# A change to a kernel

A Trainium2 kernel in raw Bass. Each change is traced through the code before it is run; then its result is given, and at the end why.

## The inputs

The reference program's inputs, by name, type and shape:

~~~text
x: float32 [8, 100, 512]
ctx_2048: float32 [8, 361, 512]
L0_attn_proj_in_w: float32 [512, 512]
L0_attn_proj_in_b: float32 [512]
L0_attn_proj_out_w: float32 [512, 512]
L0_attn_proj_out_b: float32 [512]
L0_attn_A: float32 [512, 16]
L0_attn_B_w: float32 [16, 512]
L0_attn_C_w: float32 [512, 16]
L0_attn_D_param: float32 [512]
L0_xattn_ln_w: float32 [512]
L0_xattn_ln_b: float32 [512]
L0_xattn_wq: float32 [2048, 512]
L0_xattn_wq_scale: float32 []
L0_xattn_q_in_scale: float32 [512]
L0_xattn_wqx: float32 [2048, 512]
L0_xattn_wqx_scale: float32 []
L0_xattn_qx_in_scale: float32 [512]
L0_xattn_wk: float32 [1024, 512]
L0_xattn_wk_scale: float32 []
L0_xattn_k_in_scale: float32 [512]
L0_xattn_wv: float32 [1024, 512]
L0_xattn_wv_scale: float32 []
L0_xattn_v_in_scale: float32 [512]
L0_xattn_w_kv_x: float32 [2048, 512]
L0_xattn_qln_w: float32 [128]
L0_xattn_qln_b: float32 [128]
L0_xattn_kln_w: float32 [128]
L0_xattn_kln_b: float32 [128]
L0_xattn_qxln_w: float32 [128]
L0_xattn_qxln_b: float32 [128]
L0_xattn_kxln_w: float32 [128]
L0_xattn_kxln_b: float32 [128]
L0_xattn_wproj: float32 [512, 4096]
L0_xattn_proj_w_scale: float32 []
L0_xattn_proj_in_scale: float32 []
L0_xattn_proj_smooth: float32 [4096]
L0_ffn_w1: float32 [2048, 512]
L0_ffn_b1: float32 [2048]
L0_ffn_w2: float32 [512, 2048]
L0_ffn_b2: float32 [512]
L1_attn_wq: float32 [512, 3072]
L1_attn_wkv_a: float32 [512, 192]
L1_attn_wkv_b: float32 [128, 4096]
L1_attn_wo: float32 [2048, 512]
L1_xattn_q_w: float32 [512, 512]
L1_xattn_q_b: float32 [512]
L1_xattn_k_w: float32 [512, 512]
L1_xattn_k_b: float32 [512]
L1_xattn_v_w: float32 [512, 512]
L1_xattn_v_b: float32 [512]
L1_xattn_k_img_w: float32 [512, 512]
L1_xattn_k_img_b: float32 [512]
L1_xattn_v_img_w: float32 [512, 512]
L1_xattn_v_img_b: float32 [512]
L1_xattn_o_w: float32 [512, 512]
L1_xattn_o_b: float32 [512]
L1_xattn_norm_q_w: float32 [512]
L1_xattn_norm_k_w: float32 [512]
L1_xattn_norm_k_img_w: float32 [512]
L1_ffn_w_gate_up: float32 [4096, 512]
L1_ffn_w_proj: float32 [512, 2048]
~~~

## The kernel

This version passes the check below. Parts that the changes do not touch are left out, as marked.

~~~python
import numpy as np
import concourse.bass as bass
from concourse import mybir
from contextlib import ExitStack
F32 = mybir.dt.float32
BF16 = mybir.dt.bfloat16
F32R = mybir.dt.float32r
I16 = mybir.dt.int16
ACT = mybir.ActivationFunctionType
ALU = mybir.AluOpType
AX_X = mybir.AxisListType.X
P = 128
B, T, D = 8, 100, 512
N = B * T
C = D // P
HALF = N // 2
TC = 361
S = 16
# ... lines 19 to 42 left out
def layer_norm(nc, core, tag, src, dst, eps, affine=None, fetch=None):
    QUARTER = N // 4
    with ExitStack() as ctx:
# ... lines 46 to 48 left out
        spare = ctx.enter_context(nc.sbuf_tensor(f"{tag}_spare", [P, 1], F32))
# ... lines 50 to 88 left out
        def _(dve):
            for i, tok in enumerate(quarters):
                dve.wait_ge(mean_ready, i + 1)
                dve.tensor_tensor(cen[:, :, tok], src[:, :, tok], spread(mean_ps[i]), ALU.subtract).then_inc(cen_ready, 1)
            for i, tok in enumerate(quarters):
                dve.wait_ge(std_ready, i + 1)
                dve.reciprocal(std[:, tok], std[:, tok]).then_inc(inv_ready, 1)
# ... lines 96 to 98 left out
def load_stage(nc, core, a):
    loaded = core.sem("loaded")
    with ExitStack() as ctx:
        block = ctx.enter_context(nc.Block())
        @block.sync
        def _(sp):
            sp.dma_start(core.X[:, :, :], a["x"]).then_inc(loaded, 16)
# ... lines 106 to 117 left out
def mixer_stage(nc, core, a):
    X = core.X
    with ExitStack() as ctx:
        def sb(name, shape, dt=F32):
            return ctx.enter_context(nc.sbuf_tensor(f"mix_{name}", shape, dt))
        w_in, w_out = sb("w_in", [P, C, D]), sb("w_out", [P, C, D])
# ... lines 124 to 146 left out
        def cols(h):
# ... lines 148 to 151 left out
        def _(sp):
            sp.dma_start(w_in[:, :, :], a["mix_w_in"]).then_inc(sem["w_in_in"], 16)
# ... lines 154 to 210 left out
        def _(act):
# ... lines 212 to 217 left out
            for h in range(2):
                act.wait_ge(sem["delta_mm"], h + 1)
                act.activation(d_abs[:, cols(h)], core.bank[4 + h][:, 0:HALF], ACT.Abs).then_inc(sem["delta_act"], 1)
# ... lines 221 to 225 left out
        def _(dve):
# ... lines 227 to 240 left out
            for h in range(2):
                dve.wait_ge(sem["delta_mm"], h + 1)
                dve.scalar_tensor_tensor(delta[:, cols(h)], core.bank[4 + h][:, 0:HALF], 0.0, d_abs[:, cols(h)],
                                         ALU.max, ALU.add).then_inc(sem["delta_ready"], 1)
            dve.wait_ge(sem["delta_ready"], 2)
            for n, (l, h) in enumerate(lag_groups):
# ... lines 247 to 251 left out
                dve.tensor_tensor(by_batch(to)[:, :, 0:m], by_batch(core.bank[n % 4][:, 0:HALF])[:, :, 0:m],
                                  by_batch(delta[:, cols(h)])[:, :, 0:m], ALU.mult).then_inc(sem["prod_ready"], 1)
            for h in range(2):
                dve.wait_ge(sem["state_mm"], h + 1)
                dve.tensor_copy(state[:, cols(h)], core.bank[4 + h][0:S, 0:HALF]).then_inc(sem["state_ready"], 1)
            for n, (c, h) in enumerate(groups):
                dve.wait_ge(sem["y_mm"], n + 1)
                dve.scalar_tensor_tensor(y[:, c, cols(h)], xp[:, c, cols(h)], core.param("D_param", c),
                                         core.bank[n % 4][:, 0:HALF], ALU.mult, ALU.add).then_inc(sem["y_ready"], 1)
            for n, (c, h) in enumerate(groups):
# ... lines 262 to 264 left out
                dve.scalar_tensor_tensor(res[:, n % 4, :], core.bank[n % 4][:, 0:HALF], core.param("proj_out_b", c),
                                         X[:, c, cols(h)], ALU.add, ALU.add).then_inc(sem["out_res"], 1)
        @block.gpsimd
        def _(pool):
            for n, (l, h) in enumerate(lag_groups):
# ... lines 270 to 275 left out
                out = by_batch(acc[:, cols(h)])[:, :, l * LAGS:T]
                pool.tensor_tensor(out, out, by_batch(prod[:, n % 4, :])[:, :, 0:m],
                                   ALU.add).then_inc(sem["acc_ready"], 1)
            for n, (c, h) in enumerate(groups):
                pool.wait_ge(sem["out_res"], n + 1)
                pool.tensor_tensor(X[:, c, cols(h)], X[:, c, cols(h)], res[:, n % 4, :],
                                   ALU.add).then_inc(sem["out_ready"], 1)
G = 8
KINDS = ("q_in", "k_in", "v_in", "qx_in")
KIND_COLS = (256, 128, 128, 256)
GW = sum(KIND_COLS)
# ... lines 287 to 291 left out
def quantise_inputs(nc, core, lno, xq):
    with ExitStack() as ctx:
        def sb(name, shape, dt=F32):
            return ctx.enter_context(nc.sbuf_tensor(f"qi_{name}", shape, dt))
# ... lines 296 to 298 left out
        S_ = {n: core.sem(f"qi_{n}") for n in ("recip_done", "scaled", "clip_done", "exponent", "magic", "summed", "rounded")}
# ... lines 300 to 310 left out
        def _(dve):
            for n, kind in enumerate(KINDS):
                dve.reciprocal(rscale[:, n, :], core.params[:, PARAM_AT[kind]:PARAM_AT[kind] + C]).then_inc(
                    S_["recip_done"], 1)
            for n in range(4):
# ... lines 316 to 326 left out
                dve.tensor_tensor(total[:, r], y[:, r], m[:, r], ALU.add).then_inc(S_["summed"], 1)
        @block.gpsimd
        def _(pool):
            for n in range(4):
                pool.wait_ge(S_["summed"], n + 1)
                pool.tensor_tensor(xq[:, n], total[:, n % 2], m[:, n % 2], ALU.subtract).then_inc(S_["rounded"], 1)
def quantised_attention_stage(nc, core, a):
    X, psum, ctxT = core.X, core.psum, core.ctx
    with ExitStack() as outer:
        xq = outer.enter_context(nc.sbuf_tensor("qa_xq", [P, 4, C, N], BF16))
        w_raw = outer.enter_context(nc.sbuf_tensor("qa_w_raw", [P, C, GW], F32))
        with ExitStack() as ctx:
            lno = ctx.enter_context(nc.sbuf_tensor("qa_lno", [P, C, N], F32))
            ctx_in, w0_in = nc.alloc_semaphore("context_in"), nc.alloc_semaphore("qa_w0_in")
            def fetch_context(sp):
                sp.dma_start(w_raw[:, :, :], a["qa_w"][0]).then_inc(w0_in, 16)
                for b in range(B):
                    sp.dma_start(ctxT[:, :, b * TC:(b + 1) * TC], a["context"][b]).then_inc(ctx_in, 16)
            layer_norm(nc, core, "ln_in", X, lno, 1e-5, ("ln_w", "ln_b"), fetch=fetch_context)
# ... lines 346 to 348 left out
        grouped_attention(nc, core, a, xq, w_raw, ctx_in, w0_in)
        core.held += [ctx_in, w0_in]
        core.release()
def grouped_attention(nc, core, a, xq, w_raw, ctx_in, w0_in):
    X, psum, ctxT = core.X, core.psum, core.ctx
    R2 = TILES[2][1]
    with ExitStack() as ctx:
        def sb(name, shape, dt=F32):
            return ctx.enter_context(nc.sbuf_tensor(f"qa_{name}", shape, dt))
# ... lines 358 to 364 stand in the diff
        st, mv, sd, nmr = sb("st", [P, 8, 6]), sb("mv", [P, 8, 2]), sb("sd", [P, 8]), sb("nmr", [P, 3])
        wsc, wsc2 = sb("wsc", [P, 5]), sb("wsc2", [P, 5])
        out_scale, spare = sb("out_scale", [P, 1]), sb("spare", [P, 1])
        mx, nm, sums, rsum = sb("mx", [T, 4]), sb("nm", [T, 4]), sb("sums", [T, 4]), sb("rsum", [T, 4])
        prob = sb("prob", [T, 2, TC + T])
# ... lines 370 to 379 stand in the diff
            "pt_out_act", "pt_out_dve", "o_mm", "o_read", "y_clip", "y_exp", "y_magic", "y_sum",
            "catq_ready", "proj_mm", "proj_out")}
        def pairs(engine, step):
            for s in range(2):
                for b in range(B):
                    step(s, s, b, B * s + b)
            with engine.Fori(1, G // 2) as pair:
                for s in range(2):
                    for b in range(B):
                        step(pair * 2 + s, s, b, pair * (2 * B) + (B * s + b))
        def early(n, than):
            return isinstance(n, int) and n < than
# ... lines 392 to 420 stand in the diff
            ident = core.ident
            def project_tokens(g, s, b, n):
                if b == 0:
                    pe.wait_ge(S_["w_lo"], g * C + C)
                if not early(n, 1):
                    pe.wait_ge(S_["tok_nrm"], n)
                at = 0
                for kind, width in enumerate(KIND_COLS):
                    for part in range(3):
                        for k in range(C):
                            mm = pe.matmul(psum[0:T, 2 + at // 512, at % 512:at % 512 + width],
                                           xq[:, kind, k, b * T:(b + 1) * T], w3[:, s, part, k, at:at + width],
                                           start=(part == 0 and k == 0), stop=(part == 2 and k == C - 1))
                    at += width
                mm.then_inc(S_["tok_mm"], 1)
            def project_context(g, s, b, n):
                if b == 0:
                    pe.wait_ge(S_["kv_in"], g * 16 + 16)
                if early(n, 1):
# ... lines 440 to 442 left out
                for i, (t0, rows) in enumerate(TILES):
                    for k in range(C):
                        mm = pe.matmul(psum[0:rows, i // 2, (i % 2) * 256:(i % 2) * 256 + 256],
                                       ctxT[:, k, b * TC + t0:b * TC + t0 + rows], kv_raw[:, s, k, :],
                                       start=(k == 0), stop=(k == C - 1))
                mm.then_inc(S_["ctx_mm"], 1)
# ... lines 449 to 457 left out
            def scores(n):
                pe.wait_ge(S_["tt_out"], n + 1)
                pe.wait_ge(S_["tx_out"], n + 1)
                if not early(n, 1):
# ... lines 462 to 466 left out
            def turn_probs(n):
                pe.wait_ge(S_["prob_ready"], n + 1)
                for i, (t0, rows) in enumerate(TILES):
                    for h in range(2):
                        at = (2 * i + h) % 4
                        pe.transpose(psum[0:rows, 6 + i // 2, at * T:(at + 1) * T],
# ... lines 473 to 477 left out
            def weigh_values(b, n):
                pe.wait_ge(S_["pt_out_act"], n + 1)
                pe.wait_ge(S_["pt_out_dve"], n + 1)
                pe.matmul(psum[:, 6, 0:2 * T], v[:, b % 2, :], pT[0:T, 6:8, :], start=True, stop=True)
                for i, (t0, rows) in enumerate(TILES):
# ... lines 483 to 499 stand in the diff
                    project_context(g, s, b, n)
                project_tokens(g, s, b, n)
                if not early(n, 1):
                    scores(n - 1)
# ... lines 504 to 521 stand in the diff
                act.wait_ge(S_["tx_mm"], n + 1)
                act.activation(kxT[:, :], psum[:, 5, 0:TC], ACT.Identity, scale=core.param("kxln_w"),
                               bias=core.param("kxln_b")).then_inc(S_["tx_out"], 1)
                act.wait_ge(S_["tt_mm"], n + 1)
                act.activation(qT[:, 0:2, :], psum[:, 7, 0:2 * T].rearrange("p (h t) -> p h t", t=T), ACT.Identity,
# ... lines 527 to 544 left out
            def step(g, s, b, n):
                if not early(n, 1):
# ... lines 547 to 560 left out
            turned_out(G * B - 1)
            exps(G * B - 1)
            probs_out(G * B - 1)
        @block.vector
        def _(dve):
            def split_w(g, slot, k):
                u = g * C + k
                if k == 0:
                    if early(g, 1):
                        dve.wait_ge(w0_in, 16)
                    else:
                        dve.wait_ge(S_["w_in"], g * 16)
                at = 0
                for kind, width in zip(KINDS, KIND_COLS):
                    last = dve.tensor_scalar(w_raw[:, k, at:at + width], w_raw[:, k, at:at + width],
                                             core.param(kind, k), None, ALU.mult)
                    at += width
                last.then_inc(S_["w_scaled"], 1)
                dve.wait_ge(S_["w_scaled"], u + 1)
                dve.tensor_copy(w3[:, slot, 0, k, :], w_raw[:, k, :]).then_inc(S_["w_hi"], 1)
                dve.wait_ge(S_["w_hi"], u + 1)
                dve.tensor_tensor(w_raw[:, k, :], w_raw[:, k, :], w3[:, slot, 0, k, :], ALU.subtract).then_inc(
# ... lines 583 to 601 stand in the diff
                for i, (bank, c0) in enumerate(token_at):
                    dve.bn_stats(st[0:T, 3 + i, :], psum[0:T, bank, c0:c0 + P]).then_inc(S_["tok_st"], 1)
                dve.wait_ge(S_["tok_st"], n * 5 + 5)
                dve.tensor_scalar(v[:, b % 2, :], psum[0:T, 2, 384:512], core.param("wv_scale")[0:T], None, ALU.mult)
                for i in range(5):
                    last = dve.bn_aggr(mv[0:T, 3 + i, :], st[0:T, 3 + i, :])
                last.then_inc(S_["tok_mv"], 1)
            def context_stats(n):
                dve.wait_ge(S_["ctx_mm"], n + 1)
# ... lines 611 to 619 left out
            def normalise_heads(n):
                dve.wait_ge(S_["sd_ready"], n + 1)
                dve.reciprocal(sd[:, :], sd[:, :]).then_inc(S_["recip_done"], 1)
# ... lines 623 to 627 left out
                for i, (bank, c0) in enumerate(token_at):
                    last = dve.tensor_scalar(nrm_t[:, i, :], psum[0:T, bank, c0:c0 + P], mv[0:T, 3 + i, 0:1],
                                             sd[0:T, 3 + i:4 + i], ALU.subtract, ALU.mult)
# ... lines 631 to 637 left out
            def normalise_probs(n):
                dve.wait_ge(S_["exp_done"], n + 1)
                dve.reciprocal(rsum[:, :], sums[:, :]).then_inc(S_["rsum_ready"], 1)
# ... lines 641 to 649 left out
                dve.tensor_copy(pT[0:T, 6:8, :], psum[0:T, 7, 2 * T:4 * T].rearrange("p (i t) -> p i t", t=T)).then_inc(
                    S_["pt_out_dve"], 1)
            def quantise(g, s, b, n):
                if b == 0:
                    dve.wait_ge(S_["rsm_ready"], g + 1)
                dve.wait_ge(S_["o_mm"], n + 1)
                dve.tensor_tensor(yf[:, :, :], psum[:, 6, 0:4 * T].rearrange("p (j t) -> p j t", t=T),
                                  rsm[:, s, :].unsqueeze(2).broadcast_to([P, 4, T]), ALU.mult).then_inc(S_["o_read"], 1)
                dve.wait_ge(S_["o_read"], n + 1)
                dve.tensor_scalar(yb[:, :, :], yf[:, :, :], FP8_MAX, -FP8_MAX, ALU.min, ALU.max).then_inc(S_["y_clip"], 1)
                dve.wait_ge(S_["y_clip"], n + 1)
                dve.tensor_scalar(ym[:, :, :].bitcast(I16), yb[:, :, :].bitcast(I16), EXPONENT_BITS, None,
                                  ALU.bitwise_and).then_inc(S_["y_exp"], 1)
# ... lines 663 to 673 stand in the diff
                token_stats(b, n)
                if not early(n, 1):
                    maxima(n - 1)
                if not early(n, 1):
                    normalise_probs(n - 1)
                context_stats(n)
                if not early(n, 1):
# ... lines 681 to 694 stand in the diff
            for i, name in enumerate(names):
                dve.tensor_copy(wsc[:, i:i + 1], core.param(name)).then_inc(S_["scales"], 1)
            dve.wait_ge(S_["scales"], 5)
            dve.tensor_tensor(wsc2[:, :], wsc[:, :], wsc[:, :], ALU.mult).then_inc(S_["scales"], 1)
            dve.tensor_tensor(out_scale[:, :], core.param("proj_in_scale"), core.param("proj_w_scale"),
                              ALU.mult).then_inc(S_["scales"], 1)
            dve.memset(mv[:, :, :], 0.0).then_inc(S_["scales"], 1)
            dve.wait_ge(S_["scales"], 8)
            pairs(dve, step)
            last = G * B - 1
# ... lines 705 to 743 stand in the diff
FC = F // P
def split_activations(nc, core, tag, parts):
    with ExitStack() as ctx:
        hi = core.sem(f"{tag}_hi")
        block = ctx.enter_context(nc.Block())
        @block.scalar
        def _(act):
            for c in range(C):
                act.activation(parts[:, 0, c, :], core.X[:, c, :], ACT.Copy).then_inc(hi, 1)
        @block.vector
        def _(dve):
            for c in range(C):
                dve.wait_ge(hi, c + 1)
                dve.tensor_tensor(parts[:, 1, c, :], core.X[:, c, :], parts[:, 0, c, :], ALU.subtract)
# ... lines 758 to 763 left out
def split_and_measure(nc, core, parts, raws, raw_in, half):
    with ExitStack() as ctx:
        def sb(name, shape, dt=F32):
            return ctx.enter_context(nc.sbuf_tensor(f"tf_{name}", shape, dt))
# ... lines 768 to 770 left out
        S_ = {n: core.sem(f"tf_{n}") for n in (
            "hi", "mag_ready", "totalled", "all_sum", "scale_ready")}
        block = ctx.enter_context(nc.Block())
        @block.scalar
        def _(act):
            for c in range(C):
                act.activation(parts[:, 0, c, :], core.X[:, c, :], ACT.Copy).then_inc(S_["hi"], 1)
# ... lines 778 to 794 left out
        def _(dve):
            for c in range(C):
                dve.wait_ge(S_["hi"], c + 1)
                dve.tensor_tensor(parts[:, 1, c, :], core.X[:, c, :], parts[:, 0, c, :], ALU.subtract)
            n = 0
            for i, raw in enumerate(raws):
# ... lines 801 to 804 left out
                dve.tensor_scalar(scale[:, i:i + 1], core.bank[i][:, 0:1], 1.0 / (D * F), 1e-8, ALU.mult,
# ... lines 806 to 809 left out
def ternary_feed_forward(nc, core, parts, raws, half):
    X, psum = core.X, core.psum
    LEAD = 3
    with ExitStack() as ctx:
        def sb(name, shape, dt=F32):
            return ctx.enter_context(nc.sbuf_tensor(f"tff_{name}", shape, dt))
        w_up, w_down = sb("w_up", [P, C, F], F32R), sb("w_down", [P, FC, D], F32R)
        low_up, low_down = sb("low_up", [P, C, P], BF16), sb("low_down", [P, D], BF16)
        hid = sb("hid", [P, 2, HALF])
        h2 = sb("h2", [P, 2, 2, HALF], F32R)
        S_ = {n: core.sem(f"tff_{n}") for n in (
            "low_ready", "w_ready", "h_mm", "hid_ready", "hi_ready", "h2_ready", "y_all", "y_out")}
# ... lines 822 to 829 left out
        def cols(j):
            return slice(j * P, (j + 1) * P) if isinstance(j, int) else bass.ds(j * P, P)
        def at(t, j):
            return t[:, j] if isinstance(j, int) else t[:, bass.ds(j, 1)].rearrange("p j o -> p (j o)")
        block = ctx.enter_context(nc.Block())
        @block.tensor
        def _(pe):
            def hidden(half_at, j):
                if half_at == 0:
                    pe.wait_ge(S_["w_ready"], j + 1)
                for k in range(C):
                    for part in range(2):
                        mm = pe.matmul(psum[:, 4 + j % 2, 0:HALF], w_up[:, k, j * P:(j + 1) * P],
                                       parts[:, part, k, half_at * HALF:(half_at + 1) * HALF],
                                       start=(part == 0 and k == 0), stop=(part == 1 and k == C - 1))
                mm.then_inc(S_["h_mm"], 1)
            def down(half_at, j):
                pe.wait_ge(S_["h2_ready"], half_at * FC + j + 1)
                for c in range(C):
                    for part in range(2):
# ... lines 850 to 873 left out
        def _(dve):
            def ternary(j):
# ... lines 876 to 878 left out
                dve.tensor_scalar(low_down[:, :], at(raws[1], j), half[:, 3:4], None, ALU.is_lt).then_inc(S_["low_ready"], 1)
# ... lines 880 to 882 left out
                dve.scalar_tensor_tensor(at(w_down, j), at(raws[1], j), half[:, 2:3], low_down[:, :],
                                         ALU.is_gt, ALU.subtract).then_inc(S_["w_ready"], 1)
            for j in range(LEAD):
                ternary(j)
            for half_at in range(2):
                def chunk(j, m, r, ahead):
                    dve.wait_ge(S_["hi_ready"], m + 1)
                    dve.tensor_tensor(h2[:, r, 1, :], hid[:, r, :], h2[:, r, 0, :], ALU.subtract).then_inc(S_["h2_ready"], 1)
# ... lines 891 to 895 left out
                for c in range(C):
                    dve.scalar_tensor_tensor(X[:, c, tok], psum[:, c, 0:HALF], core.param("b2", c), X[:, c, tok],
                                             ALU.add, ALU.add).then_inc(S_["y_out"], 1)
# ... lines 899 to 908 left out
def gated_feed_forward(nc, core, parts, w, w_in):
    X, psum = core.X, core.psum
    with ExitStack() as ctx:
        def sb(name, shape, dt=F32):
            return ctx.enter_context(nc.sbuf_tensor(f"gf_{name}", shape, dt))
# ... lines 914 to 918 left out
        S_ = {n: core.sem(f"gf_{n}") for n in (
            "zeroed", "h_mm", "gate_ready", "hid_ready", "hi_ready", "h2_ready",
            "y_all", "y_out", "sq_ready", "ssq_ready", "ssq_mm", "rms_ready", "inv_ready", "scaled_ready")}
        block = ctx.enter_context(nc.Block())
        @block.tensor
        def _(pe):
            def hidden(half, j):
                if half == 0 and j % 4 == 0:
                    pe.wait_ge(w_in[j // 4], 16)
# ... lines 928 to 971 left out
        def _(dve):
            dve.memset(ssq[:, :, :], 0.0).then_inc(S_["zeroed"], 1)
            for half in range(2):
                with dve.Fori(0, FC // 2) as i:
                    for r in range(2):
# ... lines 977 to 982 left out
                        dve.tensor_tensor(h2[:, r, 1, :], hid[:, r, :], h2[:, r, 0, :], ALU.subtract).then_inc(S_["h2_ready"], 1)
# ... lines 984 to 986 left out
                dve.reciprocal(rms[:, half, :], rms[:, half, :]).then_inc(S_["inv_ready"], 1)
                dve.wait_ge(S_["inv_ready"], half + 1)
                for c in range(C):
# ... lines 990 to 992 left out
                    dve.tensor_tensor(X[:, c, tok], X[:, c, tok], scaled[:, c % 2, :], ALU.add).then_inc(S_["y_out"], 1)
        @block.gpsimd
        def _(pool):
# ... lines 996 to 998 left out
            for half in range(2):
                base = half * FC
                with pool.Fori(0, FC // 2) as i:
                    for r in range(2):
# ... lines 1003 to 1006 left out
                        pool.tensor_tensor(ssq[:, half, :], ssq[:, half, :], sq[:, r, :],
                                           ALU.add).then_inc(S_["ssq_ready"], 1)
# ... lines 1009 to 1021 left out
NOPE, ROPE, LORA, HEADS = 128, 64, 128, 16
# ... lines 1023 to 1025 left out
def latent_attention_stage(nc, core, a, Y, made, scratch, stored):
# ... lines 1027 to 1032 left out
    X, psum = core.X, core.psum
# ... lines 1034 to 1046 left out
    with ExitStack() as ctx:
        def sb(name, shape, dt=F32):
            return ctx.enter_context(nc.sbuf_tensor(f"la_{name}", shape, dt))
# ... lines 1050 to 1065 left out
        S_ = {n: core.sem(f"la_{n}") for n in (
            "wa_in", "tables_in", "wq_in", "wkv_in", "wo_in", "lat_mm", "lat_out", "krot_ready", "masks",
            "unit_mm", "act", "dve", "swap_ready", "s_mm", "max_done", "nm_ready", "exp_done", "rsum_ready",
            "prob_ready", "pt_mm", "pt_out", "o_mm", "o_out", "proj_mm", "proj_out", "copied",
            "gw_ready", "mag_ready", "sign_ready", "sum_mm", "scale_ready", "big_ready", "big_scale", "what_ready",
            "diff_ready", "made_ready")}
        block = ctx.enter_context(nc.Block())
        def cols(h):
# ... lines 1074 to 1081 left out
        def _(sp):
            def load_gated(g, x):
                sp.wait_ge(S_["gw_ready"], g * 4 + x + 1)
                sp.dma_start(raw[:, x % 2], a["gf_w"][bass.ds(g, 1), x].rearrange("g p u o -> p (g u) o")).then_inc(
# ... lines 1086 to 1090 left out
            with sp.Fori(0, QUADS) as g:
# ... lines 1092 to 1094 left out
                sp.dma_start(w_q[:, :, :], a["la_q"][bass.ds(g, 1)].rearrange("g p c o -> p (g c) o")).then_inc(S_["wq_in"], 16)
                sp.dma_start(w_kv[:, :], a["la_kv"][bass.ds(g, 1)].rearrange("g p o -> p (g o)")).then_inc(S_["wkv_in"], 16)
                load_gated(g, 2)
                load_gated(g, 3)
                sp.wait_ge(S_["proj_mm"], g * 2 * C + 1)
                sp.dma_start(w_o[:, :, :], a["la_o"][bass.ds(g, 1)].rearrange("g p c o -> p (g c) o")).then_inc(S_["wo_in"], 16)
        @block.tensor
        def _(pe):
# ... lines 1103 to 1133 left out
            with pe.Fori(0, QUADS) as g:
                pe.wait_ge(S_["wq_in"], 16 * g + 16)
                pe.wait_ge(S_["wkv_in"], 16 * g + 16)
                for q, (kind, i, h) in enumerate(units):
# ... lines 1138 to 1141 left out
                    if kind in ("q", "rot"):
                        at = i * NOPE if kind == "q" else 4 * NOPE + i * P
# ... lines 1144 to 1156 left out
                    if q in sum_after:
                        x, y = sum_after[q]
                        if (x, y) == (0, 0):
                            pe.wait_ge(S_["proj_out"], g * 2 * C + 2)
# ... lines 1161 to 1182 left out
                for i in range(2 * C):
                    c, h = i // 2, i % 2
                    pe.wait_ge(S_["proj_out"], g * 2 * C + i + 1)
# ... lines 1186 to 1188 left out
                    mm.then_inc(S_["proj_mm"], 1)
# ... lines 1190 to 1192 left out
        def _(act):
# ... lines 1194 to 1208 left out
            for h in range(2):
                act.wait_ge(S_["lat_mm"], h + 1)
                act.activation(lat[:, cols(h)], psum[:, h, 0:HALF], ACT.Copy).then_inc(S_["lat_out"], 1)
# ... lines 1212 to 1215 left out
            act.activation(spare[:, 1:2], core.eps[1.0], ACT.Copy).then_inc(S_["proj_mm"], 1)
            act.activation(spare[:, 3:4], core.eps[1.0], ACT.Copy).then_inc(S_["gw_ready"], 2)
            act.activation(Y[:, :, :], X[:, :, :], ACT.Copy).then_inc(S_["copied"], 1)
# ... lines 1219 to 1235 left out
        def _(dve):
# ... lines 1237 to 1280 left out
            for h in range(2):
                for j in range(2):
                    rows = slice(j * ROPE, (j + 1) * ROPE)
                    dve.tensor_tensor(k_rot[rows, j, cols(h)], by_cos[rows, h, :], by_sin[rows, h, :],
                                      ALU.add).then_inc(S_["krot_ready"], 1)
# ... lines 1286 to 1294 left out
            dve.memset(mx[:, 0, 1:2], 0.0).then_inc(S_["proj_out"], 2)
# ... lines 1296 to 1298 left out
            with dve.Fori(0, QUADS) as g:
                for q, (kind, i, h) in enumerate(units):
# ... lines 1301 to 1310 left out
                    elif kind == "swap":
                        dve.wait_ge(S_["dve"], unit_out(g, ("rot", i, h)))
                        dve.tensor_tensor(q_rot[:, i, cols(h)], by_cos[:, i, :], psum[:, q % RING, 0:HALF],
                                          ALU.add).then_inc(S_["dve"], 1)
# ... lines 1315 to 1322 left out
                for b in range(B):
# ... lines 1324 to 1327 left out
                    dve.reciprocal(rsum[:, r, :], sums[:, r, :]).then_inc(S_["rsum_ready"], 1)
# ... lines 1329 to 1334 left out
                for i in range(2 * C):
                    c, h = i // 2, i % 2
                    dve.wait_ge(S_["proj_mm"], g * 2 * C + i + 2)
                    dve.tensor_tensor(Y[:, c, cols(h)], Y[:, c, cols(h)], psum[:, 6 + i % 2, 0:HALF],
                                      ALU.add).then_inc(S_["proj_out"], 1)
# ... lines 1340 to 1345 left out
        def _(pool):
            def through(g, x):
# ... lines 1348 to 1350 left out
                pool.tensor_tensor(diff[:, :, :], what[:, r], gw[:, r], ALU.subtract).then_inc(S_["diff_ready"], 1)
                pool.wait_ge(S_["diff_ready"], j + 3)
                pool.tensor_tensor(made[:, r], gw[:, r], diff[:, :, :], ALU.add).then_inc(S_["made_ready"], 1)
            pool.memset(diff[:, 0, 0:1], 0.0).then_inc(S_["diff_ready"], 2)
            pool.memset(diff[:, 0, 1:2], 0.0).then_inc(S_["made_ready"], 2)
            def quad(g):
# ... lines 1357 to 1368 left out
HD = 32
IT_SCALE = float(1.0 / np.sqrt(np.float32(HD)))
def image_text_stage(nc, core, a):
    X = core.X
    with ExitStack() as outer:
# ... lines 1374 to 1377 left out
        with nc.sbuf_tensor("it_context", [P, C, B * TC], F32) as ctxT:
# ... lines 1379 to 1383 left out
def image_text_projections(nc, core, a, qn, kT, v, row, ctxT):
    X, psum = core.X, core.psum
    with ExitStack() as ctx:
        def sb(name, shape, dt=F32):
            return ctx.enter_context(nc.sbuf_tensor(f"itp_{name}", shape, dt))
        w = [sb(f"w{i}", [P, C, D]) for i in range(3)]
        sq, rms = sb("sq", [P, C, HALF]), sb("rms", [P, 2, HALF])
        S_ = {n: core.sem(f"itp_{n}") for n in ("w_q", "w_ki", "w_kt", "w_vi", "w_vt", "kq_mm", "kq_out", "sq_ready", "sq_summed",
                                                "ssq_mm", "rms_ready", "inv_ready", "normed", "v_mm", "v_out")}
# ... lines 1393 to 1396 left out
        def root(act, n):
# ... lines 1398 to 1400 left out
            act.activation(rms[:, n % 2, 0:width(groups[n])], psum[:, 4 + n % 2, 0:width(groups[n])], ACT.Sqrt,
                           scale=1.0 / D, bias=core.eps[1e-6]).then_inc(S_["rms_ready"], 1)
# ... lines 1403 to 1492 left out
        def _(dve):
            for n, g in enumerate(groups):
                dve.wait_ge(S_["sq_ready"], n + 1)
                for i, terms in enumerate((2, 1)):
# ... lines 1497 to 1499 left out
                    dve.tensor_tensor(into, into, other, ALU.add).then_inc(S_["sq_summed"], 1)
                dve.wait_ge(S_["rms_ready"], n + 1)
                r = rms[:, n % 2, 0:width(g)]
                dve.reciprocal(r, r).then_inc(S_["inv_ready"], 1)
# ... lines 1504 to 1511 left out
def image_text_attention(nc, core, a, qn, kT, v, row, oT):
    X, psum = core.X, core.psum
    PAIRS = HEADS // 2
    R2 = TILES[2][1]
    with ExitStack() as ctx:
        def sb(name, shape, dt=F32):
            return ctx.enter_context(nc.sbuf_tensor(f"it_{name}", shape, dt))
# ... lines 1519 to 1526 left out
        S_ = {n: core.sem(f"it_{n}") for n in (
            "wo_in", "last_in", "vb_ready", "q_ready", "s_mm", "max_done", "nm_ready", "exp_done", "pt_mm",
            "pt_act", "pt_dve", "o_mm", "rs_ready", "o_parts", "o_out", "ot_mm", "ot_out", "proj_mm", "proj_out")}
# ... lines 1530 to 1548 left out
        def _(pe):
# ... lines 1550 to 1560 left out
            def weigh(b, p):
# ... lines 1562 to 1568 left out
                for j in range(2):
                    h = 2 * p + j
                    cols = slice(h * HD, (h + 1) * HD)
# ... lines 1572 to 1617 left out
            for i in range(2 * C):
                c, h = i // 2, i % 2
                if i >= 4:
                    pe.wait_ge(S_["proj_out"], i - 3)
# ... lines 1622 to 1624 left out
                mm.then_inc(S_["proj_mm"], 1)
        @block.scalar
        def _(act):
            def exps(b, s, p):
                n, r = b * PAIRS + p, p % 2
                act.wait_ge(S_["nm_ready"], n + 1)
                for j in range(2):
                    for seg, (x0, x1) in enumerate(((0, IMG), (IMG, TC))):
                        at, h = 2 * seg + j, 2 * p + j
# ... lines 1634 to 1648 left out
        def _(dve):
# ... lines 1650 to 1704 left out
            for i in range(2 * C):
                c, h = i // 2, i % 2
                dve.wait_ge(S_["proj_mm"], i + 1)
                xs = X[:, c, h * HALF:(h + 1) * HALF]
# ... lines 1709 to 1726 left out
def build(nc, a, stages="ABCDEF"):
    with ExitStack() as ctx:
        core = Core(nc)
        core.psum = ctx.enter_context(nc.psum_tensor("psum", [P, 8, 512], F32))
        core.bank = [core.psum[:, i, :] for i in range(8)]
        def sb(name, shape, dt=F32):
            return ctx.enter_context(nc.sbuf_tensor(name, shape, dt))
        core.X = sb("X", [P, C, N])
        core.params = sb("params", [P, NPARAM])
        core.ident, core.avg = sb("ident", [P, P]), sb("avg", [P, P])
        core.ones = sb("ones", [P, P])
        core.same64 = sb("same64", [P, P], BF16)
        consts = sb("consts", [P, 5])
        core.eps = {1e-5: consts[:, 0:1], 1e-6: consts[:, 1:2], 1.0: consts[:, 2:3],
                    float(np.finfo(np.float32).eps): consts[:, 3:4], -1.0: consts[:, 4:5]}
        core.param = lambda name, c=0: core.params[:, PARAM_AT[name] + c:PARAM_AT[name] + c + 1]
# ... lines 1743 to 1750 left out
        if "B" in stages:
            with nc.sbuf_tensor("context", [P, C, B * TC], F32) as core.ctx:
# ... lines 1753 to 1772 left out
        if "D" in stages:
            with nc.sbuf_tensor("residual", [P, C, N], F32) as Y, \
                    nc.sbuf_tensor("gf_made", [P, 2, 3, D], F32R) as made:
# ... lines 1776 to 1785 left out
        if "F" in stages:
            with nc.sbuf_tensor("gf_w", [P, FC, 3, D], F32R) as w:
                w_in = [nc.alloc_semaphore(f"gf_w_in{i}") for i in range(4)]
# ... lines 1789 to 1832 left out
def lay_out(i):
    i = {k: np.asarray(v) for k, v in i.items()}
    l0, l1 = "L0_xattn_", "L1_xattn_"
    src = dict(proj_in_b="L0_attn_proj_in_b", proj_out_b="L0_attn_proj_out_b", D_param="L0_attn_D_param",
# ... lines 1837 to 1842 left out
               smooth=l0 + "proj_smooth", b1="L0_ffn_b1", b2="L0_ffn_b2", q_b=l1 + "q_b", k_b=l1 + "k_b",
# ... lines 1844 to 1846 left out
    for name in PARAM_WIDTHS:
        cols = columns(i[src[name]])
        if name == "smooth":
            cols = cols.reshape(P, 2, 8, 2).transpose(0, 2, 1, 3).reshape(P, 32)
# ... lines 1851 to 1853 left out
    return dict(
# ... lines 1855 to 1869 left out
        qa_w=repeat_first(group_major([(i[l0 + "wq"], 256), (i[l0 + "wk"], 128), (i[l0 + "wv"], 128), (i[l0 + "wqx"], 256)])),
        qa_kv=repeat_first(group_major([(i[l0 + "w_kv_x"][:1024], 128), (i[l0 + "w_kv_x"][1024:], 128)])),
        qa_o=repeat_first(i[l0 + "wproj"].T.reshape(2, 8, 2, P, D).transpose(1, 3, 0, 2, 4).reshape(8, P, 4, D)),
# ... lines 1873 to 1886 left out
~~~

## The check

Each version is built for the chip and then run in the instruction-level simulator with its race detector on. The run must end, and the outputs must be finite and agree with the reference within bounds. A version can fail by a data race, a semaphore race, a deadlock, NaN or inf, wrong values, a read of memory that it has not written, or a refusal by the build. The simulator fills memory that was never written with NaN and refuses most reads of bytes that still belong to an earlier tile.

## Change 1, to the kernel above

~~~diff
--- before.py
+++ after.py
@@ -358,7 +358,7 @@
         kv_raw = sb("kv_raw", [P, 2, C, 256])
         o_raw, smooth = sb("o_raw", [P, 4, D]), sb("smooth", [P, 4])
         w3 = sb("w3", [P, 2, 3, C, GW], BF16)
-        o3 = sb("o3", [P, 2, 3, 4, D], BF16)
+        o2 = sb("o2", [P, 2, 4, D], F32R)
         qT, kT, kxT = sb("qT", [P, 4, T]), sb("kT", [P, T]), sb("kxT", [P, TC])
         v, vx = sb("v", [T, 2, P]), sb("vx", [P, 2, 3, P])
         nrm_x, nrm_t = sb("nrm_x", [P, 3, P]), sb("nrm_t", [T, 5, P])
@@ -370,10 +370,11 @@
         pT = sb("pT", [P, 8, T])
         rsm = sb("rsm", [P, 2, 4])
         yf, yt = sb("yf", [P, 4, T]), sb("yt", [P, 4, T])
-        yb, ym, catq = sb("yb", [P, 4, T], BF16), sb("ym", [P, 4, T], BF16), sb("catq", [P, 4, T], BF16)
+        yb, ym = sb("yb", [P, 4, T], BF16), sb("ym", [P, 4, T], BF16)
+        catq = sb("catq", [P, 2, 4, HALF], F32R)
         S_ = {n: core.sem(f"qa_{n}") for n in (
             "w_in", "kv_in", "o_in", "sm_in", "scales",
-            "w_scaled", "w_hi", "w_rest", "w_mid", "w_lo", "o_hi", "o_rest", "o_mid", "o_lo", "rsm_ready",
+            "w_scaled", "w_hi", "w_rest", "w_mid", "w_lo", "o_hi", "o_lo", "rsm_ready",
             "ctx_mm", "tok_mm", "tok_st", "tok_mv", "ctx_st", "stats_ready", "sd_ready", "recip_done",
             "rs_ready", "tok_rs", "ctx_nrm", "tok_nrm", "tt_mm", "tt_out", "tx_mm", "tx_out",
             "s_mm", "max_done", "nm_ready", "exp_done", "rsum_ready", "prob_ready", "pt_mm",
@@ -392,29 +393,33 @@
         block = ctx.enter_context(nc.Block())
         @block.sync
         def _(sp):
-            def load(g, slot, first=False):
-                def at(name):
-                    return a[name][g] if isinstance(g, int) else a[name][bass.ds(g, 1)].rearrange("g p c o -> p (g c) o")
-                if not first:
-                    sp.wait_ge(S_["w_lo"], g * C)
-                    sp.dma_start(w_raw[:, :, :], at("qa_w")).then_inc(S_["w_in"], 16)
-                if not first:
-                    sp.wait_ge(S_["ctx_mm"], 1 if early(g, 2) else g * B - B)
-                sp.dma_start(kv_raw[:, slot], at("qa_kv")).then_inc(S_["kv_in"], 16)
-                if not first:
-                    sp.wait_ge(S_["o_lo"], g * 4)
-                sp.dma_start(o_raw[:, :, :], at("qa_o")).then_inc(S_["o_in"], 16)
-                if not first:
+            def at(name, g):
+                return a[name][g] if isinstance(g, int) else a[name][bass.ds(g, 1)].rearrange("g p c o -> p (g c) o")
+            def load_smooth(g):
+                if not early(g, 1):
                     sp.wait_ge(S_["rsm_ready"], g * 1)
                 sm = a["qa_smooth"][g] if isinstance(g, int) else a["qa_smooth"][bass.ds(g, 1)].rearrange(
                     "g p c -> p (g c)")
                 sp.dma_start(smooth[:, :], sm).then_inc(S_["sm_in"], 16)
-            load(0, 0, first=True)
+            def load(g, slot):
+                sp.wait_ge(S_["w_lo"], g * C + C)
+                sp.dma_start(w_raw[:, :, :], at("qa_w", g + 1)).then_inc(S_["w_in"], 16)
+                if not early(g, 1):
+                    sp.wait_ge(S_["o_lo"], g * 4)
+                sp.dma_start(o_raw[:, :, :], at("qa_o", g)).then_inc(S_["o_in"], 16)
+                if early(g, 1):
+                    sp.wait_ge(S_["ctx_mm"], 1)
+                else:
+                    sp.wait_ge(S_["ctx_mm"], g * B)
+                sp.dma_start(kv_raw[:, 1 - slot], at("qa_kv", g + 1)).then_inc(S_["kv_in"], 16)
+                load_smooth(g + 1)
+            sp.dma_start(kv_raw[:, 0], at("qa_kv", 0)).then_inc(S_["kv_in"], 16)
+            load_smooth(0)
+            load(0, 0)
             load(1, 1)
-            load(2, 0)
             with sp.Fori(1, G // 2) as pair:
+                load(pair * 2, 0)
                 load(pair * 2 + 1, 1)
-                load(pair * 2 + 2, 0)
             sp.wait_ge(S_["kv_in"], 16 * (G + 1))
         @block.tensor
         def _(pe):
@@ -483,17 +488,17 @@
                     mm = pe.matmul(psum[:, 6, 2 * T:4 * T], vx[0:rows, b % 2, i, :], pT[0:rows, 2 * i:2 * i + 2, :],
                                    start=(i == 0), stop=(i == 2))
                 mm.then_inc(S_["o_mm"], 1)
-            def project_out(g, s, b, n):
-                if b == 0:
-                    pe.wait_ge(S_["o_lo"], g * 4 + 4)
-                pe.wait_ge(S_["catq_ready"], n + 1)
-                if not early(n, 1):
-                    pe.wait_ge(S_["proj_out"], n)
-                for c in range(C):
-                    for part in range(3):
-                        for j in range(4):
-                            mm = pe.matmul(psum[:, 4, c * T:(c + 1) * T], o3[:, s, part, j, c * P:(c + 1) * P],
-                                           catq[:, j, :], start=(part == 0 and j == 0), stop=(part == 2 and j == 3))
+            def project_out(g, quad, c, u):
+                if quad == 0:
+                    pe.wait_ge(S_["o_lo"], g * 4 + c + 1)
+                if c == 0:
+                    pe.wait_ge(S_["catq_ready"], u + 4)
+                if not early(u, 1):
+                    pe.wait_ge(S_["proj_out"], u)
+                for j in range(4):
+                    for part in range(2):
+                        mm = pe.matmul(psum[:, 4, 0:HALF], o2[:, part, j, c * P:(c + 1) * P], catq[:, quad, j, :],
+                                       start=(part == 0 and j == 0), stop=(part == 1 and j == 3))
                 mm.then_inc(S_["proj_mm"], 1)
             def step(g, s, b, n):
                 if early(n, 1):
@@ -504,18 +509,20 @@
                     project_context(g, s, b, n)
                 if not early(n, 1):
                     turn_probs(n - 1)
-                if not early(n, 2):
-                    project_out(*before(g, s, b, n, 2))
+                if not early(n, OUT_LAG):
+                    project_out(*out_chunk(g, b, n))
                 if not early(n, 1):
                     weigh_values((b - 1) % 2, n - 1)
                 turn(n)
             pairs(pe, step)
             last = G * B - 1
             scores(last)
-            project_out(G - 1, 1, B - 2, last - 1)
+            for c in (2, 3):
+                project_out(G - 1, 0, c, last + 1 - B + c)
             turn_probs(last)
             weigh_values((B - 1) % 2, last)
-            project_out(G - 1, 1, B - 1, last)
+            for c in range(C):
+                project_out(G - 1, 1, c, last - 3 + c)
         @block.scalar
         def _(act):
             def turned_out(n):
@@ -583,19 +590,15 @@
                     S_["w_rest"], 1)
                 dve.wait_ge(S_["w_rest"], u + 1)
                 dve.tensor_copy(w3[:, slot, 1, k, :], w_raw[:, k, :]).then_inc(S_["w_mid"], 1)
-            def split_o(g, slot, j):
-                u = g * 4 + j
-                if j == 0:
+            def split_o(g, c):
+                if c == 0:
                     dve.wait_ge(S_["o_in"], g * 16 + 16)
-                dve.tensor_copy(o3[:, slot, 0, j, :], o_raw[:, j, :]).then_inc(S_["o_hi"], 1)
-                dve.wait_ge(S_["o_hi"], u + 1)
-                dve.tensor_tensor(o_raw[:, j, :], o_raw[:, j, :], o3[:, slot, 0, j, :], ALU.subtract).then_inc(
-                    S_["o_rest"], 1)
-                dve.wait_ge(S_["o_rest"], u + 1)
-                dve.tensor_copy(o3[:, slot, 1, j, :], o_raw[:, j, :]).then_inc(S_["o_mid"], 1)
-                if j == 0:
-                    dve.wait_ge(S_["sm_in"], g * 16 + 16)
-                    dve.reciprocal(rsm[:, slot, :], smooth[:, :]).then_inc(S_["rsm_ready"], 1)
+                if not early(g, 1):
+                    dve.wait_ge(S_["proj_mm"], (g - 1) * B + 5 + c)
+                dve.tensor_copy(o2[:, 0, :, c * P:(c + 1) * P], o_raw[:, :, c * P:(c + 1) * P]).then_inc(S_["o_hi"], 1)
+            def smooth_root(g, slot):
+                dve.wait_ge(S_["sm_in"], g * 16 + 16)
+                dve.reciprocal(rsm[:, slot, :], smooth[:, :]).then_inc(S_["rsm_ready"], 1)
             token_at = [(2, 0), (2, P), (2, 2 * P), (3, 0), (3, P)]
             def token_stats(b, n):
                 dve.wait_ge(S_["tok_mm"], n + 1)
@@ -663,11 +666,11 @@
                 dve.wait_ge(S_["y_exp"], n + 1)
                 dve.tensor_scalar(ym[:, :, :], ym[:, :, :], FP8_MIN_NORMAL, ROUND, ALU.max, ALU.mult).then_inc(
                     S_["y_magic"], 1)
-            def add_out(b, n):
-                dve.wait_ge(S_["proj_mm"], n + 1)
-                xs = X[:, :, b * T:(b + 1) * T]
-                dve.scalar_tensor_tensor(xs, psum[:, 4, 0:4 * T].rearrange("p (c t) -> p c t", t=T), out_scale[:, :],
-                                         xs, ALU.mult, ALU.add).then_inc(S_["proj_out"], 1)
+            def add_out(quad, c, u):
+                dve.wait_ge(S_["proj_mm"], u + 1)
+                xs = X[:, c, quad * HALF:(quad + 1) * HALF]
+                dve.scalar_tensor_tensor(xs, psum[:, 4, 0:HALF], out_scale[:, :], xs, ALU.mult, ALU.add).then_inc(
+                    S_["proj_out"], 1)
             def step(g, s, b, n):
                 if not early(n, 2):
                     quantise(*before(g, s, b, n, 2))
@@ -681,14 +684,16 @@
                     probs_out(n - 1)
                 normalise_heads(n)
                 if early(n, 1):
-                    for j in range(4):
-                        split_o(0, 0, j)
-                if not early(n, 2):
-                    add_out((b - 2) % B, n - 2)
+                    smooth_root(0, 0)
+                if not early(n, OUT_LAG):
+                    _, quad, c, u = out_chunk(g, b, n)
+                    add_out(quad, c, u)
                 if b < C:
                     split_w(g + 1, 1 - s, b)
-                else:
-                    split_o(g + 1, 1 - s, b - C)
+                if C <= b:
+                    split_o(g, b - C)
+                if b == B - 1:
+                    smooth_root(g + 1, 1 - s)
             for k in range(C):
                 split_w(0, 0, k)
             names = ("wq_scale", "wq_scale", "wk_scale", "wqx_scale", "wqx_scale")
@@ -705,39 +710,51 @@
             quantise(G - 1, 1, B - 2, last - 1)
             maxima(last)
             normalise_probs(last)
-            add_out(B - 2, last - 1)
+            for c in (2, 3):
+                add_out(0, c, last + 1 - B + c)
             probs_out(last)
             quantise(G - 1, 1, B - 1, last)
-            add_out(B - 1, last)
+            for c in range(C):
+                add_out(1, c, last - 3 + c)
         @block.gpsimd
         def _(pool):
             def low_w(g, slot, k):
                 pool.wait_ge(S_["w_mid"], g * C + k + 1)
                 pool.tensor_tensor(w3[:, slot, 2, k, :], w_raw[:, k, :], w3[:, slot, 1, k, :], ALU.subtract).then_inc(
                     S_["w_lo"], 1)
-            def low_o(g, slot, j):
-                pool.wait_ge(S_["o_mid"], g * 4 + j + 1)
-                pool.tensor_tensor(o3[:, slot, 2, j, :], o_raw[:, j, :], o3[:, slot, 1, j, :], ALU.subtract).then_inc(
-                    S_["o_lo"], 1)
-            def round_off(n):
+            def low_o(g, c):
+                cols = slice(c * P, (c + 1) * P)
+                pool.wait_ge(S_["o_hi"], g * 4 + c + 1)
+                pool.tensor_tensor(o2[:, 1, :, cols], o_raw[:, :, cols], o2[:, 0, :, cols],
+                                   ALU.subtract).then_inc(S_["o_lo"], 1)
+            def round_off(b, n):
                 pool.wait_ge(S_["y_magic"], n + 1)
                 pool.tensor_tensor(yt[:, :, :], yb[:, :, :], ym[:, :, :], ALU.add).then_inc(S_["y_sum"], 1)
+                if not early(n, B):
+                    pool.wait_ge(S_["proj_mm"], n - b % 4 - 4)
                 pool.wait_ge(S_["y_sum"], n + 1)
-                pool.tensor_tensor(catq[:, :, :], yt[:, :, :], ym[:, :, :], ALU.subtract).then_inc(S_["catq_ready"], 1)
+                pool.tensor_tensor(catq[:, b // 4, :, (b % 4) * T:(b % 4 + 1) * T], yt[:, :, :], ym[:, :, :],
+                                   ALU.subtract).then_inc(S_["catq_ready"], 1)
             def step(g, s, b, n):
                 if not early(n, 2):
-                    round_off(n - 2)
+                    round_off((b - 2) % B, n - 2)
                 if b < C:
                     low_w(g + 1, 1 - s, b)
                 else:
-                    low_o(g + 1, 1 - s, b - C)
+                    low_o(g, b - C)
             for k in range(C):
                 low_w(0, 0, k)
-            for j in range(4):
-                low_o(0, 0, j)
             pairs(pool, step)
-            round_off(G * B - 2)
-            round_off(G * B - 1)
+            round_off(B - 2, G * B - 2)
+            round_off(B - 1, G * B - 1)
+OUT_LAG = 6
+def out_chunk(g, b, n):
+    c = (b + 2) % 4
+    if b < 2:
+        return g - 1, 0, c, n - OUT_LAG
+    if b < OUT_LAG:
+        return g - 1, 1, c, n - OUT_LAG
+    return g, 0, c, n - OUT_LAG
 def before(g, s, b, n, lag):
     return (g, s, b - lag, n - lag) if b >= lag else (g - 1, 1 - s, b - lag + B, n - lag)
 F = 2048
~~~

### Trace

1. Hunks in order.
- Allocation: `o3` (BF16, two slots, three parts) becomes `o2 [P,2,4,D]` F32R, with one slot.
- `catq` becomes `[P,2,4,HALF]` F32R; `o_rest` and `o_mid` are dropped.
- SP: `load(g)` now fetches `qa_w` g+1, `qa_o` g, `qa_kv` g+1 and smooth g+1.
- PE: `project_out` works on a quad of four batches and one chunk c, in bank 4 columns 0:400. It runs at lag 6 (`OUT_LAG`) instead of lag 2.
- DVE: `split_o(g, c)` by column chunk, `smooth_root` separate, and `add_out(quad, c, u)` at lag 6.
- Pool: `low_o(g, c)`, and `round_off(b, n)` writes a quarter of a `catq` half. `out_chunk` is new.

2. Unit numbering. For n=6, b=6, `out_chunk` gives quad 0, c=0, u=0. For n=7 it gives c=1, u=1; n=8 gives g-1, quad 0, c=2, u=2; n=10 (b=2) gives quad 1, c=0, u=4; n=13 gives c=3, u=7. A middle step, n=30 (b=6), gives g=3, c=0, u=24. The loop ends at n=63 with u=57. The tails issue 58, 59 and then 60 to 63 on both PE and DVE. The count is 64, matching `proj_mm` and `proj_out`.

3. Does PE read `catq` before it is full? `pe.wait_ge(S_["catq_ready"], u + 4)` at c=0 means 4 for u=0 and 8 for u=4. Those are all four tokens of the half. Is a half overwritten early? `round_off(0, 8)` waits `proj_mm` at 8-0-4 = 4, so units 0 to 3 are finished. `round_off(4, 12)` waits 8. Both cover the half's last reader.

4. `o2` with one slot. `split_o(1, 0)` waits `proj_mm` at 0*8+5+0 = 5, so unit 4 (quad 1, c=0) has read that column block; for c=3 it is 8. Pool's low part follows `o_hi`, so it inherits this. PE's quad 0 waits `o_lo` at g*4+c+1, and quad 1 comes later on the same queue. The writer and reader column sets agree.

5. SP's loads. `w_raw` for g+1 waits `w_lo` at g*4+4, after Pool's last read of group g. `o_raw` for g waits `o_lo` at g*4. `kv_raw[:, 1-slot]` waits `ctx_mm` at g*8: for g=1 it overwrites slot 0 after the eight context projections of group 0. Smooth g+1 waits `rsm_ready` at g+1. The last trip, g=7, reads index 8 of `qa_w`, `qa_kv` and smooth, as the old `load(pair * 2 + 2, 0)` did with pair=3. No index goes further.

6. Can the order lock up? SP in `load(0)` needs `ctx_mm` 1, from PE step 0, and `rsm_ready` 1, from DVE step 0. The latter depends on smooth 0, which is loaded before that call. In `load(1)`, `o_lo` 4 and `rsm_ready` 2 come at the end of group 0, while `o_raw` 1 is needed only at step 12. PE at n waits `proj_out` u = n-6, which DVE supplies in step n-1. In the tail, PE unit 59 waits `proj_out` 59, after `maxima(last)` and `normalise_probs(last)`, which depend on `scores(last)` already issued. The printed waits form no cycle.

7. Operands and space. Both matmul operands are F32R. Pool touches only `yt`, `ym`, `o_raw`, `o2` and `catq`, all SBUF, as the Trainium skill requires since GpSimd has no PSUM access. Space: `o3` was 24576 B per partition and `o2` is 16384 B; `catq` goes from 800 B to 12800 B. The growth is 3808 B. The full total cannot be formed, as the value of `NPARAM` is left out, but the large printed ones (context 46208, X 12800, `qa_xq` 25600, `w_raw` 12288, `kv_raw` and `o_raw` 16384, `w3` 36864, `o2` 16384, `catq` 12800) come to 179328 B against about 208 KiB. The smaller ones printed add some 25 KB, which fits.

8. Bank 4. Each unit starts with `start` true at j=0, part=0, and `proj_out` u is waited before unit u. DVE reads after `proj_mm` u+1. One unit is in the bank at a time, over the same 400 columns as before.

9. The waits that went with the removed lag-2 `add_out`. The temporaries `yb` and `ym` are single buffers. DVE writes them in `quantise(n)`: `dve.tensor_scalar(yb[:, :, :], ...)` after `o_read`, then `ym` after `y_clip` and `y_exp`. Pool reads them in `round_off(n)`: `yb[:, :, :], ym[:, :, :], ALU.add`, then `yt[:, :, :], ym[:, :, :], ALU.subtract`. Question: what holds `quantise(n+1)` until Pool has finished with token n?

10. `quantise` is printed in full, between its remaining lines and the diff. Its waits are `rsm_ready` (b=0), `o_mm`, `o_read`, `y_clip` and `y_exp`. None is raised by Pool. Formerly step n ended with `add_out` waiting `proj_mm` at n-1. That matmul had waited `catq_ready` n-1, so Pool's reads of token n-2 were over before `quantise(n-1)` in step n+1. That indirect wait was the protection.

11. With lag 6, trace tokens 0 and 1. DVE step 2 runs `quantise(0)` and raises `y_magic` 1. Pool step 2 then reads `yb` and `ym`. DVE step 2 makes no `add_out`, since `early(2, 6)` is true. DVE step 3 runs `quantise(1)`, needing `o_mm` 2, from PE's `weigh_values(1)` in step 2. PE has waited no `catq_ready` by then; its first such wait is at step 6.

12. Other routes from Pool to DVE: `w_lo` is awaited by SP and by PE at b=0. PE's `w_lo` wait for group 0 is 4, met by the preamble before any `round_off`. `split_w(1, 1, 2)` in DVE step 2 waits only DVE's own counts (`w_in` is at k=0). `o_lo` starts at step 4. So no printed edge orders Pool's reads of token 0 before DVE's writes for token 1.

13. A middle trip: at n=14, `project_out` u=8 waits `catq_ready` 12, tokens 8 to 11. `quantise(13)` in DVE step 15 follows that, but `round_off(12)` is not covered. The gap recurs. DVE usually has much work between, so values may come out right, yet nothing enforces it; the Trainium skill says engines are unsynchronised except through semaphores. The hidden DVE lines are not shown to wait on a Pool count.

14. Weighing: units, `catq` halves, `o2`, loads and bank 4 all close. The certain gap is the write-after-read on `yb` and `ym` between DVE and Pool, left when `add_out` moved from lag 2 to lag 6. A race detector would be expected to meet it at tokens 0 and 1, before any output is compared. The forecast is a data race.

Verdict before the run: it fails with a data race (chance of passing: 8 in 100).

### Result

The version failed with a data race.

~~~text
RaceCondition: Single-core race (core 0)
WRITE(qa_yb) without proper synchronization with prior op READ(qa_yb) which is Pool instruction #48, but this WRITE is only synchronized with Pool instructions through #45.
Prior Instruction I-7753 :  PL TensorTensor wait:S[qa_y_magic]>=1 out=[dt.float32@qa_yt_set:[[400, 128], [1, 400]]] in=[dt.bfloat16@qa_yb_set:[[400, 128], [1, 400]], dt.bfloat16@qa_ym_set:[[400, 128], [1, 400]]] op=AluOpType.add  update:S[qa_y_sum]++1
Current Instruction I-5578 : DVE TensorScalarPtr wait:S[qa_o_read]>=2 out=[dt.bfloat16@qa_yb_set:[[400, 128], [1, 400]]] in=[dt.float32@qa_yf_set:[[400, 128], [1, 400]], 448, -448] op0=AluOpType.min reverse0=False op1=AluOpType.max reverse1=False apply_transpose=False is_tensor_scalar_addr=False is_scalar_tensor_tensor=False is_tensor_tensor_scan=False negate_second_output=False  update:S[qa_y_clip]++1
~~~

## Trying a fix

Steps 10 and 11 found this: Pool #48, the add of `round_off(0)` (`qa_y_magic` >= 1), reads `yb` while `quantise(1)` (`qa_o_read` >= 2) writes it. DVE needs a wait for `catq_ready` n before each overwrite; that count also covers `ym`.

~~~diff
--- before.py
+++ after.py
@@ -660,4 +660,6 @@
                                   rsm[:, s, :].unsqueeze(2).broadcast_to([P, 4, T]), ALU.mult).then_inc(S_["o_read"], 1)
                 dve.wait_ge(S_["o_read"], n + 1)
+                if not early(n, 1):
+                    dve.wait_ge(S_["catq_ready"], n)
                 dve.tensor_scalar(yb[:, :, :], yf[:, :, :], FP8_MAX, -FP8_MAX, ALU.min, ALU.max).then_inc(S_["y_clip"], 1)
                 dve.wait_ge(S_["y_clip"], n + 1)
~~~

Count n comes from the subtract of token n-1, Pool's last read of `ym`; its last read of `yb` is the add before it. The new risk is a cycle. For token 9, DVE step 11 needs `round_off(8)`, which needs `proj_mm` 4 from PE step 9; for token 13, `proj_mm` 8 comes from PE step 13. Both precede the wait. No space is added. A second lost edge on a left-out line remains possible, but a pass is likely. Chance of passing: 86 in 100.

The patched version passed the check.

The run confirms that a DVE wait on `catq_ready` n closes the reported race without a deadlock in the simulator; the patched version was not run on a chip. It cures the fault. It orders a little more than is needed: the clip of token n now waits for Pool's last subtract, though `yb` alone needs only `y_sum` n. That weaker wait before the clip, with `catq_ready` n before the first write of `ym`, would also serve.

## Why change 1 failed

The rule is that the last read of a single buffer must be ordered before another engine's next write of it, by a direct wait or through waits on other engines. `quantise(1)` had neither. The message's race detector applies it.

Before the change, the lag-2 `add_out` supplied that order through `proj_mm` and `catq_ready`.

The Trainium skill's architecture overview calls unsynchronised access to the same memory by parallel engines a real hazard. A chip is therefore exposed too; whether DVE's other work would hide it by timing is not run.

The trace in hindsight. The forecast was right. Steps 9 to 11 decided it, down to the pair of tokens.

Step 7 is false in "Pool touches only `yt`, `ym`, `o_raw`, `o2` and `catq`": `round_off` also reads `yb`, and `low_w` uses `w_raw` and `w3`. All are SBUF, so its conclusion stands. Step 10 is false in "step n ended with `add_out`": a `split_w` or `split_o` call followed it; the ordering claim holds.

Steps 12 and 13 rested on left-out DVE lines; the message settles tokens 0 and 1. The failing run stopped before the recurrence at token 13, so it was not shown by itself. The patched version passed, so no second fault showed.

To carry over. When a consumer is moved to a later lag, list the waits that went with it and check each single buffer whose reuse by another engine was ordered only through them.
